# A change to a kernel

A Trainium2 kernel in Tile for eight cores. Each change is traced through the code before it is run; then its result is given, and at the end why.

## The inputs

From the reference program:

~~~python
kernel_name = 'mk_xattn_ffn_d1_seqx_r4_490dae'
~~~

The reference program's inputs, by name, type and shape, before any split over the cores:

~~~text
x: bfloat16 [2, 1024, 256]
ctx_1024: bfloat16 [2, 77, 256]
L0_xattn_W_attn: bfloat16 [256, 768]
L0_xattn_b_attn: bfloat16 [768]
L0_xattn_W_proj: bfloat16 [256, 256]
L0_xattn_b_proj: bfloat16 [256]
L0_ffn_W_fc: bfloat16 [1024, 256]
L0_ffn_ln_w: bfloat16 [1024]
L0_ffn_ln_b: bfloat16 [1024]
L0_ffn_W_proj: bfloat16 [256, 1024]
~~~

## The kernel

This version passes the check below.

~~~python
from contextlib import ExitStack
from concourse import bass, mybir
BF = mybir.dt.bfloat16
F32 = mybir.dt.float32
I32 = mybir.dt.int32
AL = mybir.AluOpType
AF = mybir.ActivationFunctionType
AX = mybir.AxisListType
EXT = 80
NK = 9
NEG = -1e30
UNITS = [[[0, 1], [2, 3, 4]], [[0, 1], [2, 3], [4, 5], [6, 7, 8]]]
def input_shard_spec():
    return {"x": ("core_a", None, None), "ctx_1024": ("core_a", None, None)}
def kernel(tc, ins, outs):
    nc = tc.nc
    with ExitStack() as es:
        Kern(tc, nc, ins, outs[0], es).run()
class Kern:
    def __init__(self, tc, nc, ins, out, es):
        self.tc, self.nc, self.ins, self.out = tc, nc, ins, out
        self.cp = es.enter_context(tc.sbuf_pool(name="const", bufs=1))
        self.wk = es.enter_context(tc.sbuf_pool(name="work", bufs=3))
        self.pp = es.enter_context(tc.sbuf_pool(name="pt", bufs=4))
        self.ps_s = es.enter_context(tc.psum_pool(name="ps_s", bufs=3))
        self.ps_a = es.enter_context(tc.psum_pool(name="ps_a", bufs=1))
        self.ps_m = es.enter_context(tc.psum_pool(name="ps_m", bufs=1))
    def ct(self, shape, dt, name):
        return self.cp.tile(shape, dt, name=name)
    def pm(self):
        return self.ps_m.tile([128, 512], F32, name="pm")
    def loads(self):
        nc, ins, ct = self.nc, self.ins, self.ct
        x, ctx, b_attn = ins["x"], ins["ctx_1024"], ins["L0_xattn_b_attn"]
        w_proj = ins["L0_xattn_W_proj"]
        self.xt = ct([128, 8, 256], BF, "xt")
        xv = x[0].rearrange("(t p) d -> p t d", p=128)
        def xl(eng, t2):
            eng.dma_start(out=self.xt[:, 2 * t2:2 * t2 + 2, :], in_=xv[:, 2 * t2:2 * t2 + 2, :])
        self.wa = ct([128, 2, 768], BF, "wa")
        self.brow = ct([4, 128], BF, "brow")
        self.ctxs = ct([77, 256], BF, "ctxs")
        self.bvv = ct([128, 3, 256], BF, "bvv")
        self.wTf = ct([128, 2, 1024], BF, "wTf")
        self.wTo = ct([128, 8, 256], BF, "wTo")
        self.wp = ct([128, 4, 256], BF, "wp")
        self.lnr = ct([16, 128], BF, "lnr")
        self.ones_f = ct([1, 2], F32, "ones_f")
        nc.vector.memset(self.ones_f[:], 0.0)
        dmy = ct([1, 2], F32, "dmy")
        nc.scalar.activation(out=dmy[:], in_=self.ones_f[:], func=AF.Exp)
        self.wrm = ct([128, 512], BF, "wrm")
        nc.vector.memset(self.wrm[:], 0.0)
        xl(nc.sync, 0)
        nc.scalar.dma_start(out=self.brow[:], in_=b_attn[0:512].rearrange("(t p) -> t p", p=128))
        xl(nc.sync, 1)
        nc.scalar.dma_start(out=self.ctxs[:], in_=ctx[0])
        nc.sync.dma_start(out=self.wa[:], in_=ins["L0_xattn_W_attn"].rearrange("(k p) c -> p k c", p=128))
        xl(nc.scalar, 2)
        nc.sync.dma_start(out=self.bvv[:], in_=b_attn[512:768].rearrange("(o q c) -> o q c", o=1, q=1).broadcast_to([128, 3, 256]))
        xl(nc.scalar, 3)
        nc.sync.dma_start_transpose(out=self.wTf[:], in_=ins["L0_ffn_W_fc"][:, :])
        nc.sync.dma_start_transpose(out=self.wTo[:], in_=ins["L0_ffn_W_proj"][:, :])
        nc.sync.dma_start(out=self.lnr[0:8, :], in_=ins["L0_ffn_ln_w"].rearrange("(t p) -> t p", p=128))
        nc.sync.dma_start(out=self.lnr[8:16, :], in_=ins["L0_ffn_ln_b"].rearrange("(t p) -> t p", p=128))
        nc.vector.memset(self.wp[:].rearrange("p a b -> p (a b)").bitcast(F32), 0.0)
        wpv = w_proj.rearrange("(g h r) d -> h r g d", g=4, h=4, r=16)
        for h in range(4):
            nc.sync.dma_start(out=self.wp[32 * h:32 * h + 16, :, :], in_=wpv[h])
        nc.sync.dma_start(out=self.wp[16:17, 0, :], in_=ins["L0_xattn_b_proj"].rearrange("(o c) -> o c", o=1))
    def consts(self):
        nc, ct = self.nc, self.ct
        IS = self.IS = ct([128, 160], BF, "IS")
        self.ident = IS[:, 0:128]
        V = self.V = ct([128, NK, 16, 32], BF, "V")
        self.Vi = V[:].rearrange("p k h c -> p (k h c)").bitcast(I32)
        pidx = ct([128, 1], I32, "pidx")
        nc.gpsimd.iota(pidx[:], pattern=[[0, 1]], base=0, channel_multiplier=1)
        nc.gpsimd.memset(IS[:, 0:128], 1.0)
        nc.gpsimd.affine_select(out=IS[:, 0:128], in_=IS[:, 0:128], pattern=[[1, 128]], compare_op=AL.is_equal, fill=0.0, base=0, channel_multiplier=-1)
        xi = ct([128, 212], F32, "xi")
        nc.gpsimd.iota(xi[:].rearrange("p (a b) -> p a b", b=4), pattern=[[1, 53], [0, 4]], base=-21, channel_multiplier=0, allow_small_or_imprecise_dtypes=True)
        ii = ct([128, 2, 32], F32, "ii")
        nc.gpsimd.iota(ii[:], pattern=[[0, 2], [1, 32]], base=0, channel_multiplier=0, allow_small_or_imprecise_dtypes=True)
        self.mhalf = ct([128, 2], F32, "mhalf")
        nc.gpsimd.memset(self.mhalf[:], -0.5)
        rowm = self.rowm = ct([128, 2], F32, "rowm")
        nc.gpsimd.memset(rowm[:], 1.0)
        nc.gpsimd.affine_select(out=rowm[:, 0:1], in_=rowm[:, 0:1], pattern=[[0, 1]], compare_op=AL.is_ge, fill=0.0, base=-80, channel_multiplier=1)
        nc.gpsimd.affine_select(out=rowm[:, 1:2], in_=rowm[:, 1:2], pattern=[[0, 1]], compare_op=AL.is_ge, fill=0.0, base=76, channel_multiplier=-1)
        self.onec0 = ct([128, 1], F32, "onec0")
        nc.gpsimd.tensor_tensor(out=self.onec0[:], in0=rowm[:, 0:1], in1=rowm[:, 1:2], op=AL.add)
        j = self.j = nc.gpsimd.partition_id() % 4
        nc.gpsimd.tensor_copy(out=IS[:, 128:160], in_=IS[:, 0:128].rearrange("p (g u) -> p g u", u=4)[:, :, bass.ds(j, 1)])
        self.xnT = ct([128, 2, 1152], BF, "xnT")
        self.KT = ct([128, 2, 1152], BF, "KT")
        nc.vector.memset(self.xnT[:, :, 0:EXT], 0.0)
        nc.vector.memset(self.xnT[:, :, 1104:1152], 0.0)
        nc.vector.memset(self.KT[:, :, 64:EXT], 0.0)
        nc.vector.memset(self.KT[:, :, 1104:1152], 0.0)
        nc.vector.memset(self.KT[:, :, 592:640], 0.0)
        nc.vector.memset(self.xnT[:, :, 592:640], 0.0)
        self.ones = ct([128, 128], BF, "ones")
        nc.vector.memset(self.ones[:], 1.0)
        c32i = ct([128, 2], I32, "c32i")
        nc.vector.tensor_single_scalar(c32i[:, 0:1], pidx[:], 31, op=AL.bitwise_and)
        nc.vector.tensor_scalar(out=c32i[:, 1:2], in0=pidx[:], scalar1=4, scalar2=1, op0=AL.logical_shift_right, op1=AL.bitwise_and)
        cf = ct([128, 4], F32, "cf")
        nc.vector.tensor_copy(out=cf[:, 1:2], in_=c32i[:, 0:1])
        nc.vector.tensor_copy(out=cf[:, 3:4], in_=c32i[:, 1:2])
        nc.vector.tensor_scalar(out=cf[:, 2:3], in0=cf[:, 3:4], scalar1=-1.0, scalar2=1.0, op0=AL.mult, op1=AL.add)
        self.lext = ct([128, 212], BF, "lext")
        nc.vector.tensor_scalar(out=self.lext[:], in0=xi[:], scalar1=cf[:, 1:2], scalar2=None, op0=AL.is_equal)
        self.LL = ct([128, 208], BF, "LL")
        nc.gpsimd.tensor_copy(out=self.LL[:], in_=self.lext[:, bass.ds(3 - j, 208)])
        self.cc = (cf, xi, ii)
    def consts_b(self):
        nc, ct = self.nc, self.ct
        cf, xi, ii = self.cc
        self.pmk = ct([128, 2, 128], BF, "pmk")
        nc.vector.tensor_copy(out=self.pmk[:], in_=cf[:, 2:4].unsqueeze(2).broadcast_to([128, 2, 128]))
        self.R = ct([128, 2, 32], BF, "R")
        nc.vector.tensor_scalar(out=self.R[:], in0=ii[:], scalar1=cf[:, 1:2], scalar2=NEG, op0=AL.is_le, op1=AL.mult)
    def consts2(self):
        nc, ct = self.nc, self.ct
        nc.gpsimd.memset(self.Vi[:, 0:512], 0x3F803F80)
        nc.gpsimd.tensor_copy(out=self.V[:, 0, :, 16:32], in_=self.onec0[:].unsqueeze(1).broadcast_to([128, 16, 16]))
        nc.gpsimd.memset(self.Vi[:, 512:1536], 0x3F803F80)
    def consts3(self):
        nc = self.nc
        nc.vector.tensor_scalar(out=self.bvv[:, 0, :], in0=self.bvv[:, 0, :], scalar1=self.rowm[:, 0:1], scalar2=None, op0=AL.mult)
    def ln_stats(self, tp):
        nc = self.nc
        st = self.wk.tile([128, 2, 6], F32, name="st")
        mv = self.wk.tile([128, 2, 2], F32, name="mv")
        for q in range(2):
            nc.vector.bn_stats(out=st[:, q, :], in_=self.xt[:, 2 * tp + q, :])
        for q in range(2):
            nc.vector.bn_aggr(out=mv[:, q, :], in_=st[:, q, :])
        ve = self.wk.tile([128, 2], F32, name="ve")
        nc.vector.tensor_scalar_add(ve[:], mv[:, :, 1], 1e-5)
        rs = self.wk.tile([128, 2], F32, name="rs")
        nc.gpsimd.tensor_tensor(out=rs[:], in0=ve[:], in1=self.mhalf[:], op=AL.pow)
        self.lnd[tp] = (mv, rs)
    def slot(self):
        return self.ps_s.tile([128, 2, 512], F32, name="sps")
    def warm(self, n):
        t = self.pm()
        for _ in range(n):
            self.nc.tensor.matmul(t[:], lhsT=self.wrm[:, 0:128], rhs=self.wrm[:], start=True, stop=True)
    def T1(self, t, pt):
        nc = self.nc
        for hf in range(2):
            nc.tensor.matmul(pt[:, 160 * hf:160 * hf + 160], lhsT=self.xn[t // 2][t % 2][:, 128 * hf:128 * hf + 128], rhs=self.IS[:], start=True, stop=True, skip_group_check=True)
        ptv = pt[:, 0:320].rearrange("p (h c) -> p h c", h=2)
        nc.scalar.copy(out=self.xnT[:, :, EXT + 128 * t:EXT + 128 * t + 128], in_=ptv[:, :, 0:128])
        nc.scalar.copy(out=self.xqT[:, :, 32 * t:32 * t + 32], in_=ptv[:, :, 128:160])
    def ln_norm(self, tp, eng=None):
        mv, rs = self.lnd[tp]
        self.xn[tp] = []
        for q in range(2):
            xn = self.wk.tile([128, 256], BF, name="xn%d" % q)
            (eng or self.nc.vector).tensor_scalar(out=xn[:], in0=self.xt[:, 2 * tp + q, :], scalar1=mv[:, q, 0:1], scalar2=rs[:, q:q + 1], op0=AL.subtract, op1=AL.mult)
            self.xn[tp].append(xn)
    def ln_T(self, tp, split):
        nc = self.nc
        pt = self.slot()
        for q in range(2):
            for hf in range(2):
                nc.tensor.matmul(pt[:, q, 160 * hf:160 * hf + 160], lhsT=self.xn[tp][q][:, 128 * hf:128 * hf + 128], rhs=self.IS[:], start=True, stop=True, skip_group_check=True)
        ptv = pt[:, :, 0:320].rearrange("p q (h c) -> p q h c", h=2)
        c0 = EXT + 256 * tp
        xo = self.xnT[:, :, c0:c0 + 256].rearrange("p h (q c) -> p q h c", q=2)
        if split:
            for q in range(2):
                nc.scalar.copy(out=xo[:, q], in_=ptv[:, q, :, 0:128])
        else:
            nc.scalar.copy(out=xo, in_=ptv[:, :, :, 0:128])
        nc.scalar.copy(out=self.xqT[:, :, 64 * tp:64 * tp + 64].rearrange("p h (q c) -> p q h c", q=2), in_=ptv[:, :, :, 128:160])
    def k_proj(self, pk, n, hf, eng="act"):
        nc = self.nc
        for kd in range(2):
            nc.tensor.matmul(pk, lhsT=self.wa[:, kd, 256 + 128 * hf:384 + 128 * hf], rhs=self.xnT[:, kd, EXT + 512 * n:EXT + 512 * n + 512], start=(kd == 0), stop=(kd == 1))
        if eng:
            self.k_ev(pk, n, hf, eng)
    def k_part(self, pk, n, hf, q):
        c0 = EXT + 512 * n + 256 * q
        for kd in range(2):
            self.nc.tensor.matmul(pk[:, 0:256], lhsT=self.wa[:, kd, 256 + 128 * hf:384 + 128 * hf], rhs=self.xnT[:, kd, c0:c0 + 256], start=(kd == 0), stop=(kd == 1))
    def k_pev(self, pk, n, hf, q):
        c0 = EXT + 512 * n + 256 * q
        self.nc.scalar.activation(out=self.KT[:, hf, c0:c0 + 256], in_=pk[:, 0:256], func=AF.Identity, bias=self.bcol[:, 2 + hf:3 + hf])
    def k_ev(self, pk, n, hf, eng):
        nc = self.nc
        o = self.KT[:, hf, EXT + 512 * n:EXT + 512 * n + 512]
        if eng == "act":
            nc.scalar.activation(out=o, in_=pk, func=AF.Identity, bias=self.bcol[:, 2 + hf:3 + hf])
        else:
            nc.vector.tensor_scalar(out=o, in0=pk, scalar1=self.bcol[:, 2 + hf:3 + hf], scalar2=None, op0=AL.add)
    def q_mm(self, pq, n):
        nc = self.nc
        for hf in range(2):
            for kd in range(2):
                nc.tensor.matmul(pq[:, 128 * hf:128 * hf + 128], lhsT=self.wa[:, kd, 128 * hf:128 * hf + 128], rhs=self.xqT[:, kd, 128 * n:128 * n + 128], start=(kd == 0), stop=(kd == 1))
    def q_ev(self, pq, n, hf):
        self.nc.vector.scalar_tensor_tensor(out=self.QT[:, hf, :, 128 * n:128 * n + 128], in0=pq[:, 128 * hf:128 * hf + 128].unsqueeze(1).broadcast_to([128, 2, 128]),
                                            scalar=self.bcol[:, hf:hf + 1], in1=self.pmk[:], op0=AL.add, op1=AL.mult)
    def qk1(self):
        pq = self.pm()
        self.q_mm(pq, 1)
        self.q_ev(pq, 1, 0)
        self.q_ev(pq, 1, 1)
        sl = self.slot()
        self.k_proj(sl[:, 0, :], 1, 0, "dve")
    def k_m(self, n, hf, eng):
        self.k_proj(self.pm()[:], n, hf, eng)
    def v_mm(self, pv, ks):
        nc = self.nc
        for q, k in enumerate(ks):
            o = pv[:, 256 * q:256 * q + 256]
            for kd in range(2):
                nc.tensor.matmul(o, lhsT=self.xnT[:, kd, 128 * k:128 * k + 128], rhs=self.wa[:, kd, 512:768], start=(kd == 0), stop=(kd == 1 and k != 0), skip_group_check=True)
            if k == 0:
                nc.tensor.matmul(o, lhsT=self.IS[0:77, 0:128], rhs=self.ctxs[:], start=False, stop=True, skip_group_check=True)
    def v_ev(self, pv, ks, eng=None):
        n = len(ks)
        b0 = 0 if ks[0] == 0 else 1
        o = self.V[:, ks[0]:ks[0] + n, :, 0:16]
        i = pv[:, 0:256 * n].rearrange("p (t h c) -> p t h c", t=n, h=16)
        bb = self.bvv[:, b0:b0 + n, :].rearrange("p t (h c) -> p t h c", h=16)
        if eng is None:
            self.nc.vector.tensor_tensor(out=o, in0=i, in1=bb, op=AL.add)
        else:
            tmp = self.wk.tile([128, 2, 16, 16], F32, name="vtmp")
            self.nc.scalar.copy(out=tmp[:, 0:n], in_=i)
            self.nc.gpsimd.tensor_tensor(out=o, in0=tmp[:, 0:n], in1=bb, op=AL.add)
    def v_proj(self, ks):
        pv = self.pm()
        self.v_mm(pv, ks)
        self.v_ev(pv, ks)
    def kwin(self, s, k):
        lo, hi = 128 * s, 128 * s + 128
        i0 = 0 if k == 0 else 32 * k - 20
        return max(lo, i0), hi, i0
    def s_unit(self, s, g, ui):
        nc = self.nc
        u = UNITS[s][ui]
        hf = g // 2
        wins = [self.kwin(s, k) for k in u]
        offs, o = [], 0
        for a, b, _ in wins:
            offs.append(o)
            o += 2 * (b - a)
        sps = self.slot()
        for q, k in enumerate(u):
            a, b, i0 = wins[q]
            n = b - a
            ml, mh = max(a, i0), min(b, i0 + 32)
            for pi in range(2):
                r = (2 * g + pi) % 4
                rs_ = slice(32 * r, 32 * r + 32)
                ov = sps[:, pi, offs[q]:offs[q] + 2 * n].rearrange("p (h c) -> p h c", h=2)
                nc.tensor.matmul(ov, lhsT=self.KT[rs_, hf, 128 * k:128 * k + 128], rhs=self.QT[rs_, hf, :, a:b], start=(q == 0), stop=False, skip_group_check=True)
            if mh > ml:
                for pi in range(2):
                    r = (2 * g + pi) % 4
                    rs_ = slice(32 * r, 32 * r + 32)
                    ov = sps[:, pi, offs[q]:offs[q] + 2 * n].rearrange("p (h c) -> p h c", h=2)
                    LLs = self.LL[rs_, 0:128] if k == 0 else self.LL[rs_, 80:208]
                    nc.tensor.matmul(ov[:, :, ml - a:mh - a], lhsT=LLs, rhs=self.R[rs_, :, ml - i0:mh - i0], start=False, stop=False, skip_group_check=True)
        self.su[(s, g, ui)] = (sps, wins, offs, o)
    def exp_unit(self, s, g, ui):
        sps, wins, offs, o = self.su[(s, g, ui)]
        P = self.pp.tile([128, 2, 512], BF, name="P")
        self.nc.scalar.activation(out=P[:, :, 0:o], in_=sps[:, :, 0:o], func=AF.Exp, scale=0.25)
        self.pu[(s, g, ui)] = P
    def pv_unit(self, s, g, ui):
        nc = self.nc
        _, wins, offs, o = self.su[(s, g, ui)]
        P = self.pu[(s, g, ui)]
        u = UNITS[s][ui]
        kl = NK if s else 5
        if ui == 0:
            self.acc[(s, g)] = self.ps_a.tile([128, 512], F32, name="acc")
        acc = self.acc[(s, g)]
        for q, k in enumerate(u):
            a, b, i0 = wins[q]
            n = b - a
            for h in range(4):
                pi, par = h // 2, h % 2
                pv = P[:, pi, offs[q] + par * n:offs[q] + par * n + n]
                nc.tensor.matmul(acc[32 * h:32 * h + 32, a - 128 * s:b - 128 * s], lhsT=self.V[:, k, 4 * g + h, :], rhs=pv, start=(k == 0), stop=(k == kl - 1), skip_group_check=True, tile_position=(0, 32 * h))
    def norm(self, s, g):
        nc = self.nc
        acc = self.acc[(s, g)]
        yq = self.wk.tile([128, 4, 32], F32, name="yq")
        nc.vector.transpose(out=yq[:].rearrange("p b c -> p (b c)"), in_=acc[:, 0:128])
        rec = self.wk.tile([128, 4], F32, name="rec")
        nc.vector.reciprocal(out=rec[:], in_=yq[:, :, 16])
        yn = self.wk.tile([128, 4, 32], BF, name="yn")
        nc.vector.tensor_tensor(out=yn[:], in0=yq[:], in1=rec[:].unsqueeze(2).broadcast_to([128, 4, 32]), op=AL.mult)
        nc.vector.transpose(out=self.yT[:, s, g, :], in_=yn[:].rearrange("p b c -> p (b c)"))
    def wq_abs(self, w, wid):
        wf = w[:].rearrange("p a b -> p (a b)")
        ab = self.ct([128, 2048], BF, "wabs%d" % wid)
        self.nc.vector.tensor_single_scalar(ab[:].bitcast(I32), wf.bitcast(I32), 0x7FFF7FFF, op=AL.bitwise_and)
        return ab
    def wq_gamma(self, ab, wid):
        nc = self.nc
        pg = self.pm()
        for c in range(4):
            nc.tensor.matmul(pg[32 * c:32 * c + 32, :], lhsT=self.ones[:, 0:32], rhs=ab[:, 512 * c:512 * c + 512], start=True, stop=True, tile_position=(0, 32 * c))
        gs = self.ct([128, 1], F32, "gs%d" % wid)
        nc.vector.tensor_reduce(out=gs[:], in_=pg[:], axis=AX.X, op=AL.add)
        return gs
    def wq_thr(self, gs, wid):
        nc = self.nc
        p2 = self.pm()
        nc.tensor.matmul(p2[:, 0:1], lhsT=self.q32[:], rhs=gs[:], start=True, stop=True)
        th = self.ct([128, 2], F32, "th%d" % wid)
        nc.vector.tensor_scalar(out=th[:, 0:1], in0=p2[:, 0:1], scalar1=1.0 / (1024 * 256), scalar2=1e-6, op0=AL.mult, op1=AL.add)
        nc.vector.tensor_single_scalar(th[:, 1:2], th[:, 0:1], -0.5, op=AL.mult)
        nc.vector.tensor_single_scalar(th[:, 0:1], th[:, 0:1], 0.5, op=AL.mult)
        return th
    def wq_tern(self, w, th, wid, out, eng):
        nc = self.nc
        wf = w[:].rearrange("p a b -> p (a b)")
        qa = self.ct([128, 2048], BF, "qa%d" % wid)
        qb = self.ct([128, 2048], BF, "qb%d" % wid)
        nc.vector.tensor_scalar(out=qa[:], in0=wf, scalar1=th[:, 0:1], scalar2=None, op0=AL.is_gt)
        nc.vector.tensor_scalar(out=qb[:], in0=wf, scalar1=th[:, 1:2], scalar2=None, op0=AL.is_lt)
        eng.tensor_tensor(out=out[:].rearrange("p a b -> p (a b)"), in0=qa[:], in1=qb[:], op=AL.subtract)
    def wconst(self):
        nc, ct = self.nc, self.ct
        self.q32 = ct([128, 128], F32, "q32")
        nc.gpsimd.memset(self.q32[:], 1.0 / 32.0)
    def lnw_cols(self):
        nc = self.nc
        pl = self.pm()
        nc.tensor.matmul(pl[:, 0:16], lhsT=self.lnr[:], rhs=self.IS[0:16, 0:16], start=True, stop=True)
        self.lwb = self.ct([128, 16], F32, "lwb")
        nc.vector.tensor_copy(out=self.lwb[:], in_=pl[:, 0:16])
        self.lbr = self.ct([128, 8, 128], BF, "lbr")
        nc.gpsimd.tensor_copy(out=self.lbr[:], in_=self.lwb[:, 8:16].unsqueeze(2).broadcast_to([128, 8, 128]))
    def wpr_scale(self):
        nc = self.nc
        for ht in range(8):
            nc.vector.tensor_scalar(out=self.wpr[:, ht, 0:256], in0=self.wqT[:, ht, :], scalar1=self.lwb[:, ht:ht + 1], scalar2=None, op0=AL.mult)
    def wcol(self, i):
        nc = self.nc
        p = self.pm()
        for ht in range(8):
            l, r = (self.ones[:], self.wpr[:, ht, 0:256]) if i == 0 else (self.lbr[:, ht, :], self.wqT[:, ht, :])
            nc.tensor.matmul(p[:, 0:256], lhsT=l, rhs=r, start=(ht == 0), stop=(ht == 7))
        if i == 0:
            self.cneg = self.ct([128, 256], F32, "cneg")
            nc.vector.tensor_scalar(out=self.cneg[:], in0=p[:, 0:256], scalar1=-1.0, scalar2=None, op0=AL.mult)
        else:
            self.bW = self.ct([128, 256], F32, "bW")
            nc.vector.tensor_copy(out=self.bW[:], in_=p[:, 0:256])
    def post_a(self, s):
        nc = self.nc
        px = self.pm()
        self.px = getattr(self, "px", {})
        self.px[s] = px
        nc.tensor.matmul(px[:, 0:256], lhsT=self.ident, rhs=self.xown[:, s, :], start=True, stop=False, skip_group_check=True)
        for g in range(3):
            nc.tensor.matmul(px[:, 0:256], lhsT=self.yT[:, s, g, :], rhs=self.wp[:, g, :], start=False, stop=False, skip_group_check=True)
    def post_a2(self, s):
        nc = self.nc
        px = self.px[s]
        nc.tensor.matmul(px[:, 0:256], lhsT=self.yT[:, s, 3, :], rhs=self.wp[:, 3, :], start=False, stop=True, skip_group_check=True)
        st = self.wk.tile([128, 6], F32, name="st1")
        nc.vector.bn_stats(out=st[:], in_=px[:, 0:256])
        mv = self.wk.tile([128, 2], F32, name="mv1")
        nc.vector.bn_aggr(out=mv[:], in_=st[:])
        ve = self.wk.tile([128, 1], F32, name="ve1")
        nc.vector.tensor_scalar_add(ve[:], mv[:, 1:2], 1e-5)
        rs = self.wk.tile([128, 1], F32, name="rs1")
        nc.gpsimd.tensor_tensor(out=rs[:], in0=ve[:], in1=self.mhalf[:, 0:1], op=AL.pow)
        self.pa[s] = (mv, rs)
    def post_b(self, s, act):
        nc = self.nc
        px = self.px[s]
        mv, rs = self.pa[s]
        xn = self.wk.tile([128, 256], BF, name="xn1")
        nc.vector.tensor_scalar(out=xn[:], in0=px[:, 0:256], scalar1=mv[:, 0:1], scalar2=rs[:], op0=AL.subtract, op1=AL.mult)
        pt = px
        for hf in range(2):
            nc.tensor.matmul(pt[:, 256 + 128 * hf:384 + 128 * hf], lhsT=xn[:, 128 * hf:128 * hf + 128], rhs=self.ident, start=True, stop=True, skip_group_check=True)
        x2T = self.wk.tile([128, 2, 128], BF, name="x2T")
        (nc.scalar.copy if act else nc.vector.tensor_copy)(out=x2T[:], in_=pt[:, 256:512].rearrange("p (h c) -> p h c", h=2))
        xb = self.ct([128, 256], F32, "xb%d" % s)
        if s == 0:
            nc.vector.tensor_copy(out=xb[:], in_=px[:, 0:256])
        else:
            nc.vector.tensor_tensor(out=xb[:], in0=px[:, 0:256], in1=self.bW[:], op=AL.add)
        self.pb_[s] = (x2T, xb)
    def post_c(self, s):
        nc = self.nc
        x2T, xb = self.pb_[s]
        sl = self.slot()
        ph = [sl[:, 0, :], sl[:, 1, :]]
        for hb in range(2):
            for q in range(4):
                ht = hb * 4 + q
                for kd in range(2):
                    nc.tensor.matmul(ph[hb][:, 128 * q:128 * q + 128], lhsT=self.wqf[:, kd, 128 * ht:128 * ht + 128], rhs=x2T[:, kd, :], start=(kd == 0), stop=(kd == 1))
        self.ph[s] = ph
    def post_d(self, s):
        nc = self.nc
        gT = self.ct([128, 8, 130], BF, "gT%d" % s)
        nc.gpsimd.memset(gT[:, :, 128:130], 1.0)
        for hb in range(2):
            nc.scalar.activation(out=gT[:, 4 * hb:4 * hb + 4, 0:128], in_=self.ph[s][hb].rearrange("p (a b) -> p a b", a=4), func=AF.Gelu)
        self.gT[s] = gT
    def post_e(self, s):
        nc = self.nc
        gT = self.gT[s]
        pg = (self.ps_a.tile([128, 512], F32, name="acc"))[:]
        po = self.slot()[:, 0, :]
        for hb in range(2):
            for ht in range(4 * hb, 4 * hb + 4):
                nc.tensor.matmul(pg[:, 0:129], lhsT=gT[:, ht, 0:128], rhs=gT[:, ht, 0:129], start=(ht == 0), stop=(ht == 7))
            for ht in range(4 * hb, 4 * hb + 4):
                nc.tensor.matmul(po[:, 0:256], lhsT=gT[:, ht, 0:128], rhs=self.wpr[:, ht, 0:256], start=(ht == 0), stop=(ht == 7))
        self.pe_[s] = (po, pg)
    def post_f(self, s, dst):
        nc = self.nc
        po, pg = self.pe_[s]
        xb = self.pb_[s][1]
        mu = self.wk.tile([128, 4], F32, name="mu")
        junk = self.wk.tile([128, 128], F32, name="junk")
        nc.vector.tensor_scalar(out=mu[:, 0:1], in0=pg[:, 128:129], scalar1=1.0 / 1024, scalar2=None, op0=AL.mult)
        nc.vector.tensor_tensor(out=mu[:, 2:3], in0=mu[:, 0:1], in1=mu[:, 0:1], op=AL.mult)
        nc.vector.scalar_tensor_tensor(out=junk[:], in0=pg[:, 0:128], scalar=1.0 / 1024, in1=self.ident, op0=AL.mult, op1=AL.mult, accum_out=mu[:, 1:2])
        nc.vector.tensor_scalar(out=mu[:, 3:4], in0=mu[:, 1:2], scalar1=mu[:, 2:3], scalar2=1e-5, op0=AL.subtract, op1=AL.add)
        rs2 = self.wk.tile([128, 1], F32, name="rs2")
        nc.gpsimd.tensor_tensor(out=rs2[:], in0=mu[:, 3:4], in1=self.mhalf[:, 0:1], op=AL.pow)
        t1 = self.wk.tile([128, 256], F32, name="t1")
        nc.vector.scalar_tensor_tensor(out=t1[:], in0=self.cneg[:], scalar=mu[:, 0:1], in1=po[:, 0:256], op0=AL.mult, op1=AL.add)
        nc.vector.scalar_tensor_tensor(out=dst, in0=t1[:], scalar=rs2[:], in1=xb[:], op0=AL.mult, op1=AL.add)
    def run(self):
        tc, nc, ct = self.tc, self.nc, self.ct
        self.lnd, self.su, self.pu, self.xn = {}, {}, {}, {}
        self.pa, self.pb_, self.ph, self.gT, self.pe_ = {}, {}, {}, {}, {}
        outt = [ct([128, 256], BF, "outt%d" % s) for s in range(2)]
        recv = [ct([128, 8, 256], BF, "recv%d" % s) for s in range(2)]
        self.yT = ct([128, 2, 4, 128], BF, "yT")
        self.xqT = ct([128, 2, 256], BF, "xqT")
        self.QT = ct([128, 2, 2, 256], BF, "QT")
        self.bcol = ct([128, 4], F32, "bcol")
        self.wqf = ct([128, 2, 1024], BF, "wqf")
        self.wqT = ct([128, 8, 256], BF, "wqT")
        self.wpr = ct([128, 8, 256], BF, "wpr")
        self.acc = {}
        self.xown = ct([128, 2, 256], BF, "xown")
        x = self.ins["x"]
        with tc.manual_schedule():
            self.loads()
            self.consts()
            self.warm(11)
            pb = self.ps_a.tile([128, 512], F32, name="acc")
            nc.tensor.matmul(pb[:, 0:4], lhsT=self.brow[:], rhs=self.IS[0:4, 0:4], start=True, stop=True, skip_group_check=True)
            for hf in range(2):
                nc.tensor.matmul(pb[:, 64 + 77 * hf:64 + 77 * hf + 77], lhsT=self.ctxs[:, 128 * hf:128 * hf + 128], rhs=self.IS[0:77, 0:77], start=True, stop=True, skip_group_check=True)
            nc.scalar.copy(out=self.bcol[:], in_=pb[:, 0:4])
            nc.scalar.copy(out=self.KT[:, :, 0:77], in_=pb[:, 64:218].rearrange("p (h c) -> p h c", h=2))
            self.ln_stats(0)
            self.ln_stats(1)
            self.ln_norm(0)
            self.ln_norm(1)
            self.consts_b()
            self.ln_stats(2)
            self.ln_stats(3)
            self.consts2()
            nc.gpsimd.memset(self.Vi[:, 1536:2304], 0x3F803F80)
            self.ln_T(0, True)
            self.ln_T(1, True)
            pq = self.pm()
            ksl = self.slot()
            self.q_mm(pq, 0)
            self.k_part(ksl[:, 0, :], 0, 0, 0)
            self.q_ev(pq, 0, 0)
            self.k_part(ksl[:, 1, :], 0, 0, 1)
            self.k_pev(ksl[:, 0, :], 0, 0, 0)
            vsl = self.slot()
            self.v_mm(vsl[:, 0, :], [0, 1])
            self.s_unit(0, 0, 0)
            self.exp_unit(0, 0, 0)
            self.k_pev(ksl[:, 1, :], 0, 0, 1)
            self.v_mm(vsl[:, 1, :], [2, 3])
            self.ln_norm(2)
            self.q_ev(pq, 0, 1)
            self.consts3()
            self.v_ev(vsl[:, 0, :], [0, 1])
            t4 = self.ps_a.tile([128, 512], F32, name="acc")
            self.T1(4, t4)
            t5 = self.pm()
            self.T1(5, t5)
            kh1 = self.ps_a.tile([128, 512], F32, name="acc")
            self.k_proj(kh1[:], 0, 1, None)
            self.s_unit(0, 0, 1)
            self.k_ev(kh1[:], 0, 1, "act")
            self.exp_unit(0, 0, 1)
            v45 = self.pm()
            self.v_mm(v45, [4, 5])
            self.v_ev(vsl[:, 1, :], [2, 3])
            self.ln_norm(3)
            self.v_ev(v45, [4, 5])
            batches = [[(0, g, 0), (0, g, 1)] for g in range(4)] + [[(1, g, 2 * e), (1, g, 2 * e + 1)] for g in range(4) for e in range(2)]
            fill = {}
            def at(i, f, *a):
                fill.setdefault(i, []).append((f, a))
            def k1():
                sl = self.k1sl = self.slot()
                self.k_proj(sl[:, 0, :], 1, 0, None)
                self.k_proj(sl[:, 1, :], 1, 1, None)
                self.k_ev(sl[:, 0, :], 1, 0, "dve")
            def k1b():
                self.k_ev(self.k1sl[:, 1, :], 1, 1, "act")
            def q1():
                pq = self.pm()
                self.q_mm(pq, 1)
                self.q_ev(pq, 1, 0)
                self.q_ev(pq, 1, 1)
            def v1():
                sl = self.slot()
                self.v_mm(sl[:, 0, :], [6, 7])
                self.v_mm(sl[:, 1, :], [8])
                self.v_ev(sl[:, 0, :], [6, 7])
                self.v_ev(sl[:, 1, :], [8])
            W = {0: self.wTo, 1: self.wTf}
            O = {0: self.wqT, 1: self.wqf}
            ab, gs, th = {}, {}, {}
            def absw(i):
                ab[i] = self.wq_abs(W[i], i)
            def gam(i):
                gs[i] = self.wq_gamma(ab[i], i)
            def thr(i):
                th[i] = self.wq_thr(gs[i], i)
            def tern(i, eng):
                self.wq_tern(W[i], th[i], i, O[i], eng)
            def thr(i):
                th[i] = self.wq_thr(gs[i], i)
            def dummy(k):
                acc = self.acc[self.cur]
                for _ in range(k):
                    nc.tensor.matmul(acc[:, 256:512], lhsT=self.wrm[:, 0:128], rhs=self.wrm[:, 0:256], start=False, stop=False, skip_group_check=True)
            after = {1: [k1b]}
            at(0, self.ln_T, 3, False)
            at(0, absw, 1)
            at(0, self.wconst)
            at(0, lambda: nc.gpsimd.dma_start(out=self.xown[:], in_=x[0].rearrange("(s p u) d -> p s u d", s=2, u=4)[:, :, bass.ds(self.j, 1), :]))
            at(1, q1)
            at(1, k1)
            at(2, v1)
            at(2, gam, 1)
            at(3, thr, 1)
            at(3, tern, 1, nc.gpsimd)
            at(3, absw, 0)
            at(3, dummy, 3)
            at(4, gam, 0)
            at(4, dummy, 4)
            at(5, thr, 0)
            at(5, tern, 0, nc.vector)
            at(5, self.lnw_cols)
            at(5, dummy, 4)
            at(6, self.post_a, 0)
            at(6, self.post_a2, 0)
            at(6, self.wpr_scale)
            at(7, self.post_b, 0, False)
            at(7, self.wcol, 0)
            at(8, self.wcol, 1)
            at(9, self.post_c, 0)
            at(10, dummy, 4)
            n = len(batches)
            for b in range(n):
                if b + 1 < n:
                    self.s_unit(*batches[b + 1][0])
                    self.s_unit(*batches[b + 1][1])
                    self.exp_unit(*batches[b + 1][0])
                if b == n - 1:
                    self.post_a(1)
                for q in range(2):
                    self.pv_unit(*batches[b][q])
                s, g, u = batches[b][1]
                self.cur = (s, g)
                if u == len(UNITS[s]) - 1:
                    self.norm(s, g)
                for f, a in fill.get(b, []):
                    f(*a)
                if b + 1 < n:
                    self.exp_unit(*batches[b + 1][1])
                for f in after.get(b, []):
                    f()
            outv = self.out.rearrange("b (s p u) d -> s b p u d", s=2, u=4)
            def store(s):
                for b in range(2):
                    eng = nc.sync if b == 0 else nc.scalar
                    eng.dma_start(out=outv[s, b], in_=recv[s][:, 4 * b:4 * b + 4, :])
            self.post_d(0)
            self.post_e(0)
            self.post_a2(1)
            self.post_b(1, True)
            nc.vector.tensor_tensor(out=self.pb_[0][1][:], in0=self.pb_[0][1][:], in1=self.bW[:], op=AL.add)
            self.post_f(0, outt[0][:])
            with tc.collective(replica_groups=[list(range(8))], shared_outs=[recv[0][:], recv[1][:]], sems=2) as cc:
                i0 = cc.remote_dma_broadcast_einops(recv[0][:], outt[0][:], remote_sem=cc.sems[0], repeat="R p f -> S p R f")
                self.post_c(1)
                self.post_d(1)
                self.post_e(1)
                self.post_f(1, outt[1][:])
                i1 = cc.remote_dma_broadcast_einops(recv[1][:], outt[1][:], remote_sem=cc.sems[1], repeat="R p f -> S p R f")
                cc.wait_inc(cc.sems[0], i0, acquire=[recv[0][:]])
                store(0)
                cc.wait_inc(cc.sems[1], i1, acquire=[recv[1][:]])
                store(1)
~~~

## The check

Each version is built for the chip and then run in the instruction-level simulator with its race detector on. The run must end, and the outputs must be finite and agree with the reference within bounds. A version can fail by a data race, a semaphore race, a deadlock, NaN or inf, wrong values, a read of memory that it has not written, or a refusal by the build. The simulator fills memory that was never written with NaN and refuses most reads of bytes that still belong to an earlier tile. Tile gives a tile its slot at its first write; tiles of one tag take their slots in the order in which the code first writes them, while other ready work may be reordered; a deadlock over slots is found when the kernel is built.

## Change 1, to the kernel above

~~~diff
--- before.py
+++ after.py
@@ -308,19 +308,18 @@
     def wq_gamma(self, ab, wid):
         nc = self.nc
         pg = self.pm()
-        for c in range(4):
-            nc.tensor.matmul(pg[32 * c:32 * c + 32, :], lhsT=self.ones[:, 0:32], rhs=ab[:, 512 * c:512 * c + 512], start=True, stop=True, tile_position=(0, 32 * c))
+        for c in range(16):
+            nc.tensor.matmul(pg[:, 0:1], lhsT=ab[:, 128 * c:128 * c + 128], rhs=self.ones[:, 0:1], start=(c == 0), stop=(c == 15))
         gs = self.ct([128, 1], F32, "gs%d" % wid)
-        nc.vector.tensor_reduce(out=gs[:], in_=pg[:], axis=AX.X, op=AL.add)
+        nc.vector.tensor_copy(out=gs[:], in_=pg[:, 0:1])
         return gs
     def wq_thr(self, gs, wid):
         nc = self.nc
         p2 = self.pm()
-        nc.tensor.matmul(p2[:, 0:1], lhsT=self.q32[:], rhs=gs[:], start=True, stop=True)
+        nc.tensor.matmul(p2[:, 0:1], lhsT=self.q1f[:], rhs=gs[:], start=True, stop=True)
         th = self.ct([128, 2], F32, "th%d" % wid)
-        nc.vector.tensor_scalar(out=th[:, 0:1], in0=p2[:, 0:1], scalar1=1.0 / (1024 * 256), scalar2=1e-6, op0=AL.mult, op1=AL.add)
-        nc.vector.tensor_single_scalar(th[:, 1:2], th[:, 0:1], -0.5, op=AL.mult)
-        nc.vector.tensor_single_scalar(th[:, 0:1], th[:, 0:1], 0.5, op=AL.mult)
+        nc.vector.tensor_scalar(out=th[:, 0:1], in0=p2[:, 0:1], scalar1=0.5 / (1024 * 256), scalar2=0.5e-6, op0=AL.mult, op1=AL.add)
+        nc.vector.tensor_single_scalar(th[:, 1:2], th[:, 0:1], -1.0, op=AL.mult)
         return th
     def wq_tern(self, w, th, wid, out, eng):
         nc = self.nc
@@ -332,8 +331,8 @@
         eng.tensor_tensor(out=out[:].rearrange("p a b -> p (a b)"), in0=qa[:], in1=qb[:], op=AL.subtract)
     def wconst(self):
         nc, ct = self.nc, self.ct
-        self.q32 = ct([128, 128], F32, "q32")
-        nc.gpsimd.memset(self.q32[:], 1.0 / 32.0)
+        self.q1f = ct([128, 128], F32, "q1f")
+        nc.gpsimd.memset(self.q1f[:], 1.0)
     def lnw_cols(self):
         nc = self.nc
         pl = self.pm()
@@ -379,12 +378,16 @@
         rs = self.wk.tile([128, 1], F32, name="rs1")
         nc.gpsimd.tensor_tensor(out=rs[:], in0=ve[:], in1=self.mhalf[:, 0:1], op=AL.pow)
         self.pa[s] = (mv, rs)
-    def post_b(self, s, act):
+    def post_bx(self, s):
         nc = self.nc
         px = self.px[s]
         mv, rs = self.pa[s]
-        xn = self.wk.tile([128, 256], BF, name="xn1")
+        xn = self.xn1[s] = self.wk.tile([128, 256], BF, name="xn1")
         nc.vector.tensor_scalar(out=xn[:], in0=px[:, 0:256], scalar1=mv[:, 0:1], scalar2=rs[:], op0=AL.subtract, op1=AL.mult)
+    def post_b(self, s, act):
+        nc = self.nc
+        px = self.px[s]
+        xn = self.xn1[s]
         pt = px
         for hf in range(2):
             nc.tensor.matmul(pt[:, 256 + 128 * hf:384 + 128 * hf], lhsT=xn[:, 128 * hf:128 * hf + 128], rhs=self.ident, start=True, stop=True, skip_group_check=True)
@@ -443,7 +446,7 @@
     def run(self):
         tc, nc, ct = self.tc, self.nc, self.ct
         self.lnd, self.su, self.pu, self.xn = {}, {}, {}, {}
-        self.pa, self.pb_, self.ph, self.gT, self.pe_ = {}, {}, {}, {}, {}
+        self.pa, self.pb_, self.ph, self.gT, self.pe_, self.xn1 = {}, {}, {}, {}, {}, {}
         outt = [ct([128, 256], BF, "outt%d" % s) for s in range(2)]
         recv = [ct([128, 8, 256], BF, "recv%d" % s) for s in range(2)]
         self.yT = ct([128, 2, 4, 128], BF, "yT")
@@ -543,37 +546,37 @@
                 self.wq_tern(W[i], th[i], i, O[i], eng)
             def thr(i):
                 th[i] = self.wq_thr(gs[i], i)
+            after = {1: [k1b]}
             def dummy(k):
-                acc = self.acc[self.cur]
+                t = self.pm()
                 for _ in range(k):
-                    nc.tensor.matmul(acc[:, 256:512], lhsT=self.wrm[:, 0:128], rhs=self.wrm[:, 0:256], start=False, stop=False, skip_group_check=True)
-            after = {1: [k1b]}
+                    nc.tensor.matmul(t[:], lhsT=self.wrm[:, 0:128], rhs=self.wrm[:], start=True, stop=True)
             at(0, self.ln_T, 3, False)
+            at(0, self.wconst)
             at(0, absw, 1)
-            at(0, self.wconst)
+            at(2, absw, 0)
             at(0, lambda: nc.gpsimd.dma_start(out=self.xown[:], in_=x[0].rearrange("(s p u) d -> p s u d", s=2, u=4)[:, :, bass.ds(self.j, 1), :]))
             at(1, q1)
             at(1, k1)
             at(2, v1)
             at(2, gam, 1)
+            at(3, dummy, 2)
             at(3, thr, 1)
             at(3, tern, 1, nc.gpsimd)
-            at(3, absw, 0)
-            at(3, dummy, 3)
+            at(4, dummy, 2)
             at(4, gam, 0)
-            at(4, dummy, 4)
+            at(5, dummy, 2)
             at(5, thr, 0)
             at(5, tern, 0, nc.vector)
-            at(5, self.lnw_cols)
-            at(5, dummy, 4)
             at(6, self.post_a, 0)
             at(6, self.post_a2, 0)
-            at(6, self.wpr_scale)
-            at(7, self.post_b, 0, False)
-            at(7, self.wcol, 0)
-            at(8, self.wcol, 1)
-            at(9, self.post_c, 0)
-            at(10, dummy, 4)
+            at(7, self.lnw_cols)
+            at(7, self.wpr_scale)
+            at(7, self.post_bx, 0)
+            at(8, dummy, 1)
+            at(8, self.post_b, 0, False)
+            at(9, self.wcol, 0)
+            at(10, self.wcol, 1)
             n = len(batches)
             for b in range(n):
                 if b + 1 < n:
@@ -584,6 +587,8 @@
                     self.post_a(1)
                 for q in range(2):
                     self.pv_unit(*batches[b][q])
+                if b == n - 1:
+                    self.post_c(0)
                 s, g, u = batches[b][1]
                 self.cur = (s, g)
                 if u == len(UNITS[s]) - 1:
@@ -602,6 +607,7 @@
             self.post_d(0)
             self.post_e(0)
             self.post_a2(1)
+            self.post_bx(1)
             self.post_b(1, True)
             nc.vector.tensor_tensor(out=self.pb_[0][1][:], in0=self.pb_[0][1][:], in1=self.bW[:], op=AL.add)
             self.post_f(0, outt[0][:])
~~~

### Trace

1. Hunks in diff order.
 - `wq_gamma`: four column-tiled matmuls become sixteen into `pg[:, 0:1]` (tag "pm"). `tensor_reduce` becomes a copy to `gs`.
 - `wq_thr`: `q32` becomes `q1f`; the constants are folded and one vector op goes.
 - `wconst`: `q1f` is 1.0, same 128x128 F32 size.
 - `post_b` is split: `post_bx` makes `xn1` from `px`; `post_b` does the transposes and evacuations.
 - `run`: new dict `self.xn1`.
 - `dummy` moves from columns 256:512 of `acc` to a fresh `pm()` tile.
 - Fill table: `absw(0)` moves to 2. Dummies sit at 3, 4, 5 and 8. `lnw_cols` and `wpr_scale` move to 7, after `post_a`/`post_a2` at 6. `post_bx(0)` is at 7, `post_b(0)` at 8, and the `wcol` calls at 9 and 10.
 - `post_c(0)` moves to the last trip, after the `pv_unit` calls; `post_bx(1)` precedes `post_b(1)` at the tail.

2. `wq_gamma` arithmetic. `lhsT=ab[:, 128 * c:128 * c + 128]` is [128,128] bf16 and `rhs=self.ones[:, 0:1]` is [128,1], so the output is [128,1]. For c=0 the start flag is set; c=1..14 accumulate; c=15 stops. Columns 0..2047 are all covered. `pg[m]` is the sum over all partitions and all c of column 128c+m. The 128 entries of `gs` therefore add up to the total of |w|.
 Before the change, each partition of block c held the same block sum, 32 times over, which is why 1/32 stood in `q32`. With no repetition, 1.0 is the right weight. This closes on the arithmetic.

3. `wq_thr`. `q1f` in F32 times `gs` in F32 gives the total on each partition. `0.5/(1024*256)` times the total plus `0.5e-6` equals half of the old mean plus 1e-6. `th[:,1]` is then -1.0 times that, and the old code had -0.5 times the undivided value. The values agree. `q1f` is created by `wconst` at trip 0, and its first read is `thr(1)` at trip 3. No other printed use of `q32` remains. Closed.

4. Is `absw(0)` at trip 2 early for its data? It reads `wTo`, written whole by a transposing DMA in `loads`; Tile's dependency on that tile orders the read. `ab[0]` is read by `gam(0)` at trip 4. Closed.

5. Does the split keep names straight? `self.xn1[s]` is set in `post_bx(0)` at trip 7 and read in `post_b(0)` at trip 8; for s=1 the two calls are adjacent. `self.pa[0]` comes from `post_a2(0)` at trip 6. The tag "xn1" has three slots and two users. Closed.

6. Moved reads. `wpr_scale` at 7 reads `wqT`, written by `tern(0)` at 5, and `lwb`, written by `lnw_cols` just before. `wcol(0)` at 9 reads `wpr`; `wcol(1)` at 10 reads `lbr` and `wqT`. `bW` is first read in the tail: `post_b(1)` and the add to `pb_[0][1]`. For s=0 `post_b` copies `px` without `bW`. Every name is written before its read.

7. `post_c(0)` and the three slots of "sps". At trip 11 no new `s_unit` is issued. Batch 11's two units had both `exp_unit` calls in trip 10, so slots are free when `post_c(0)` runs. It is read by `post_d(0)`, then `post_e(0)` takes a slot for `po`. `wqf` and `x2T` are long written. Closed.

8. Tag "pm". The pool `ps_m` has `bufs=1`, and `pm()` always names the tile "pm", so one slot serves every `pm()` tile. Trips 0 to 5 by hand:
 - Trip 1: `q1` takes it and its `q_ev` calls finish with it.
 - Trip 2: `gam(1)` writes, then copies `gs`.
 - Trip 3: a dummy tile of two matmuls, then `thr(1)`.
 - Trip 4: dummy, then `gam(0)`.
 - Trip 5: dummy, then `thr(0)`.
 In each case the earlier tile's last access precedes the next tile's first write. A tile that is only written, as in `dummy`, can be released after its matmuls. Closed for these trips.

9. Trips 6 to 8 on the same tag. At trip 6 `px = self.pm()` is written by `post_a(0)` and completed by `post_a2(0)`. It is kept in `self.px[0]`. Its later accesses are:
 - trip 7: `post_bx(0)` reads `px[:, 0:256]` on the vector engine;
 - trip 8: `post_b(0)` writes `px[:, 256:512]` with two matmuls, then reads both halves into `x2T` and `xb`.
 Between these stand two new tiles. At trip 7, before `post_bx(0)`, `lnw_cols` runs `pl = self.pm()` and `nc.tensor.matmul(pl[:, 0:16], ...)`. At trip 8, before `post_b(0)`, `dummy(1)` runs `t = self.pm()` and a matmul into it.
 Can the `pl` matmul get the slot? The slot is free only after `px[0]` is released, which needs all its accessors, including the two tensor-engine matmuls of `post_b(0)`, written later in code.

10. The cycle in code order. Tensor engine: the `pl` matmul waits for the release of `px[0]`; behind it stand the dummy matmul and the `post_b(0)` transposes, which must run for that release. The Trainium skill's tensor-engine page states that matmuls start and complete in program order, so the later transposes cannot overtake on the chip.
 The vector engine closes a second loop: `tensor_copy(out=self.lwb[:], in_=pl[:, 0:16])` waits for the `pl` matmul, and `post_bx(0)` stands behind it and `wpr_scale`. The Trainium skill gives that queue as strict FIFO. Thus `px[0]` never loses its readers.

11. Could reordering break the cycle? No data dependency makes `post_bx(0)` or `post_b(0)` need `lwb` or the dummy, and first writes of "pm" tiles would keep their order if `post_b(0)` were hoisted above `lnw_cols`. So if the scheduler hoisted all of that ready work, the slot would come free. The code, however, lies inside `with tc.manual_schedule():`, whose name suggests that the written order is kept; its body is not printed. In the earlier version no "pm" tile is allocated between `post_a(0)` at 6 and the end of `post_b(0)` at 7: `lnw_cols` was at 5 and the dummies used `acc`. That version never relied on such hoisting.

12. The remaining "pm" users. `wcol(0)` at 9 and `wcol(1)` at 10 each finish their tile; `post_a(1)` at 11 then holds `px[1]`, and no `pm()` call stands between it and the end of `post_b(1)`. Only trips 6 to 8 carry the conflict.

13. Weighing. Arithmetic, operands, names and "sps" slots close. The one fault found is the single "pm" slot, held by `px[0]` across two later first writes whose engines also carry the accesses that would free it. In written order this is a cycle over slots that the build reports. Hoisting by the scheduler is the only escape, and that is the uncertainty. The forecast is a deadlock.

Verdict before the run: it deadlocks (chance of passing: 27 in 100).

### Result

The version deadlocked.

~~~text
concourse.bass_interp.DeadlockException: Deadlock detected!
Tile pm_860 (needed by I-861, InstMatmult from kernel.py::339) is waiting for a slot of tag 'pm' (without tag= or offset=, a tile's tag is its name) of pool 'ps_m' (bufs=1); all of that tag's slots are held by pm_805.
If the tiles on a line above must be live at the same time, raise bufs= for their tag or give some of them another tag.
Core 0, ins I-863, InstTensorCopy from kernel.py::341 deadlocked waiting for instruction I-861, InstMatmult from kernel.py::339 to complete in instruction I-863
Core 0, ins I-865, InstTensorCopy from kernel.py::343 deadlocked waiting for instruction I-863, InstTensorCopy from kernel.py::341 to complete in instruction I-865
Core 0, ins I-866, InstTensorScalarPtr from kernel.py::347 deadlocked waiting for instruction I-863, InstTensorCopy from kernel.py::341 to complete in instruction I-866
Core 0, ins I-867, InstTensorScalarPtr from kernel.py::347 deadlocked waiting for instruction I-863, InstTensorCopy from kernel.py::341 to complete in instruction I-867
Core 0, ins I-867, InstTensorScalarPtr from kernel.py::347 deadlocked waiting for instruction I-866, InstTensorScalarPtr from kernel.py::347 to start in instruction I-867
Core 0, ins I-868, InstTensorScalarPtr from kernel.py::347 deadlocked waiting for instruction I-867, InstTensorScalarPtr from kernel.py::347 to start in instruction I-868
Core 0, ins I-870, InstTensorScalarPtr from kernels/tile_ow
~~~

## Trying a fix

Steps 9 and 10 found it: `pm_860` is `pl`, wanted by I-861 at line 339, and `pm_805`, the holder, is `px[0]`. A repair must place both `lnw_cols` and `dummy(1)` after `post_b(0)`; moving only the first would leave the same slip at trip 8.

~~~diff
--- before.py
+++ after.py
@@ -571,9 +571,9 @@
             at(6, self.post_a, 0)
             at(6, self.post_a2, 0)
-            at(7, self.lnw_cols)
-            at(7, self.wpr_scale)
             at(7, self.post_bx, 0)
+            at(8, self.post_b, 0, False)
             at(8, dummy, 1)
-            at(8, self.post_b, 0, False)
+            at(8, self.lnw_cols)
+            at(8, self.wpr_scale)
             at(9, self.wcol, 0)
             at(10, self.wcol, 1)
~~~

No `pm()` tile now starts between `post_a(0)` and the last reads in `post_b(0)`, so `px[0]` is released before the dummy and `pl` need its slot. `lwb`, `lbr` and `wpr` are still written before `wcol(0)` and `wcol(1)`. The remaining risk is a fault hidden so far: the later `post_c(0)`, or a weight near a threshold that rounds differently under the new sums. Both look small. Chance of passing: 90 in 100.

The patched version passed the check.

The run confirms the reordered trips 7 and 8 together; neither move was tried alone, and the patched version was not run on a chip. The patch cures the fault for the check. It gives up the dummy matmul ahead of the `post_b(0)` transposes and the early place of `lnw_cols` and `wpr_scale`, now behind `post_b(0)`. The code shows another place for `lnw_cols`: trip 5, where it stood before the change. The statement above that a repair must place both after `post_b(0)` is therefore too strict: the two only have to stay out of the span from the first write of `px[0]` in `post_a(0)` to its last read in `post_b(0)`, or use a tile of another tag.

## Why change 1 failed

A pool with `bufs=1` gives its one slot to the next tile of a tag at that tile's first write, and only after every access to the earlier tile; no such write, nor an instruction that waits for it, may therefore stand ahead of those accesses in the queues that carry them. Before change 1, `lnw_cols` stood at trip 5, the dummies wrote `acc`, and `post_b(0)` was complete before `wcol(0)`.

On a chip. The build stops while the instructions are being ordered, so no program exists and nothing reaches a chip.

The trace in hindsight. Steps 9 and 10 decided it. The message names the wait on `pl`; the trace's second conflict, the trip 8 dummy, is not reported separately, and the patched version moves it behind `post_b(0)`.

Step 11 left hoisting open because the body of `manual_schedule` is not printed; the result settles that no such hoisting rescued this build.

Step 5 miscounts: tag "xn1" has six users, not two, because `ln_norm` names its `q` = 1 tile "xn1" in the same pool and is called four times. Those four tiles are last read by `ln_T(3)` at trip 0, so the three slots still suffice and the slip does not touch the verdict.

To carry over. When work is moved in a Tile kernel under `manual_schedule`, list for each tag the span from a tile's first write to its last access. With one slot, look at every other tile of that tag first written inside the span, a warm-up dummy included; with n slots, at a tile first written while all of that tag's slots are held. Such a write is a fault when each tile that holds one of the tag's slots has a remaining access that stands behind it, or behind an instruction that waits for it, in an engine's queue.
